# A change to a kernel

A Trainium2 kernel in raw Bass. Each change is traced through the code before it is run; then its result is given, and at the end why.

## The inputs

The reference program's inputs, by name, type and shape:

~~~text
L0_attn_a_x: float32 [8, 1024, 128]
L0_attn_a_Wqkv: float32 [384, 128]
L0_attn_a_bqkv: float32 [384]
L0_attn_a_gq: float32 [128]
L0_attn_a_gk: float32 [128]
L0_attn_a_Wout: float32 [128, 128]
L0_attn_a_bout: float32 [128]
L0_attn_a_gout: float32 [128]
L0_attn_b_time_decay: float32 [128]
L0_attn_b_time_first: float32 [128]
L0_attn_b_time_mix_k: float32 [1, 1, 128]
L0_attn_b_time_mix_v: float32 [1, 1, 128]
L0_attn_b_time_mix_r: float32 [1, 1, 128]
L0_attn_b_Wk: float32 [128, 128]
L0_attn_b_Wv: float32 [128, 128]
L0_attn_b_Wr: float32 [128, 128]
L0_attn_b_Wo: float32 [128, 128]
L0_ffn_Wr: float32 [8, 128]
L0_ffn_br: float32 [8]
L0_ffn_Wl1: float32 [8, 128, 512]
L0_ffn_bl1: float32 [8, 512]
L0_ffn_Wl2: float32 [8, 256, 128]
L0_ffn_bl2: float32 [8, 128]
L0_ffn_biases_N: float32 [8]
~~~

## The kernel

This version passes the check below. Parts that the changes do not touch are left out, as marked.

~~~python
from contextlib import ExitStack
import concourse.bass as bass
from concourse import mybir
F32 = mybir.dt.float32
F32R = mybir.dt.float32r
BF16 = mybir.dt.bfloat16
I32 = mybir.dt.int32
U32 = mybir.dt.uint32
ALU = mybir.AluOpType
ACT = mybir.ActivationFunctionType
AX = mybir.AxisListType
P = 128
BATCH, SEQ, D = 8, 1024, 128
TOKENS = BATCH * SEQ
TPC = 4
CHUNK = TPC * P
HALVES = SEQ // CHUNK
# ... lines 18 to 20 left out
NE, TOPK, HID = 8, 2, 256
HCH = HID // P
ROW_W = D + 2
NO_RESULT = TOKENS * TOPK
XPARTS = 2
XROWS = XPARTS * P
REGION = TOKENS + XROWS
STEP = 8
XTILES = -(-(TOKENS * TOPK // XROWS + NE - 1) // STEP) * STEP
LOADED = XTILES + STEP
RES_W = D + HEADS
BT = HALVES * TPC
# ... lines 33 to 42 left out
K_TILE = K_PART + 1
K_TOKEN = K_TILE + LOADED
K_ALL = K_TOKEN + TILES
V_DECAY, V_FIRST, V_MIXK, V_MIXV, V_MIXR = range(5)
def program(nc, x, cosine, sine, consts, w_qkv, w_out, g_qk, g_qk_swapped, g_out, bias_cols, w_router,
            router_rows, w_up, w_down, up_bias, down_bias, channel, w_k, w_v, w_r, w_o, out):
    with ExitStack() as ctx:
        def sb(name, shape, dt=F32):
            return ctx.enter_context(nc.sbuf_tensor(name, shape, dt))
        def sem(name):
            return ctx.enter_context(nc.semaphore(name))
        def sem2(name):
            return [sem(f"{name}{c}") for c in range(HALVES)]
# ... lines 56 to 59 left out
        queue_dram = dram("queue_dram", [NE * REGION, ROW_W])
        result_dram = dram("result_dram", [NO_RESULT + P + STEP, D])
        split_dram = dram("split_dram", [3, B_ALL], BF16)
        k_sb = sb("k_sb", [P, K_ALL])
# ... lines 64 to 93 left out
        tail_rows = sb("tail_rows", [P, ROW_W])
        ident = k_sb[:, K_ID:K_ID + P]
        halves = lambda name, shape, dt=F32: [sb(f"{name}{c}", shape, dt) for c in range(HALVES)]
        xin = halves("xin", [P, TPC, D])
        xold = halves("xold", [P, TPC, D])
        xsum = xold
# ... lines 100 to 106 stand in the diff
        rstd = halves("rstd", [P, TPC])
        shift = halves("shift", [P, TPC])
        shift2 = halves("shift2_", [P, TPC])
        stats2 = halves("stats2_", [P, TPC, 6])
        moment2 = halves("moment2_", [P, TPC, 2])
        dev2 = halves("dev2_", [P, TPC])
        rstd2 = halves("rstd2_", [P, TPC])
        hffn_t = halves("hffn_t", [P, CHUNK])
        qkv = halves("qkv", [P, TPC, 3 * D + 1])
# ... lines 116 to 125 left out
        sumsq = halves("sumsq", [P, 2, TPC])
        qk_dev = halves("qk_dev", [P, 2, TPC])
        qk_rstd = halves("qk_rstd", [P, 2, TPC])
        state = sb("state", [P, RES_W])
        den_a = halves("den_a", [P, TPC, HEADS])
        rden = halves("rden", [P, TPC, HEADS])
        out_sum = halves("out_sum", [P, TPC])
        out_dev = halves("out_dev", [P, TPC])
        out_rstd = halves("out_rstd", [P, TPC])
        score = sb("score", [P, BT, NE])
        biased = sb("biased", [P, BT, NE])
        top8 = sb("top8", [P, BT, 8])
        top_at = sb("top_at", [P, BT, 8], U32)
        top_f = sb("top_f", [P, BT, TOPK])
        onehot = sb("onehot", [P, BT, TOPK, NE])
        member = sb("member", [P, BT, NE], BF16)
        seen = sb("seen", [P, NE], BF16)
        seen_new = sb("seen_new", [P, NE])
# ... lines 144 to 150 stand in the diff
        big = flat(rope2).rearrange("p (t k e) -> p t k e", k=TOPK, e=NE)
        small_a = squares[:].rearrange("p a j n -> p (a j n)")[:, 0:TILES * NE].rearrange("p (t e) -> p t e", e=NE)
        past, past_j = (flat(rotated[i])[:, 0:(NE - 1) * LOADED].rearrange("p (e t) -> p e t", e=NE - 1) for i in range(2))
        cos_sb, sin_sb = (flat(rotated[i]).rearrange("p (t d) -> p t d", d=D) for i in range(2))
        top_all = sb("top_all", [P, TILES])
        gate_w = sb("gate_w", [P, TILES, TOPK])
        gate_sum = sb("gate_sum", [P, TILES])
        gate_all = sb("gate_all", [P, TILES, TOPK])
        count = sb("count", [P, NE])
        count_i = sb("count_i", [P, NE], I32)
        ntile_i = sb("ntile_i", [P, NE], I32)
# ... lines 162 to 166 left out
        tail_i = sb("tail_i", [P, NE], I32)
        last_row = sb("last_row", [P, 1])
        expert_all = sb("expert_all", [P, LOADED])
# ... lines 170 to 176 stand in the diff
        gate = sb("gate", [P, BT * TOPK])
        gate4 = sb("gate4", [P, RING * TPC * TOPK])
        final_out = xsum + xmid
# ... lines 180 to 186 left out
        hmix_t = halves("hmix_t", [P, CHUNK])
        qf, attn = halves("qf", [P, TPC, D]), halves("attn", [P, TPC, D])
        qf_t, attn_t = halves("qf_t", [P, CHUNK]), halves("attn_t", [P, CHUNK])
# ... lines 190 to 202 left out
        banks = ctx.enter_context(nc.psum_tensor("banks", [P, 8, CHUNK], F32))
        bank = [banks[:, i, :] for i in range(8)]
        tiles4 = lambda a: a.rearrange("p (j n) -> p j n", j=TPC)
        ps_half = [bank[0], bank[1]]
# ... lines 207 to 211 left out
        ps_score = ps_small[:, 0:BT * NE].rearrange("p (j e) -> p j e", e=NE)
        ps_rank = ps_small[:, 64:64 + BT * NE].rearrange("p (j e) -> p j e", e=NE)
# ... lines 214 to 216 left out
        pair = lambda i: banks[:, i:i + 2, :].rearrange("p a n -> p (a n)")
        ps_r = pair(0)
        ps_turn3 = bank[3]
        ps_k, ps_v = pair(4), pair(6)
# ... lines 221 to 224 left out
        x_loaded, xold_loaded, x_stored = sem2("x_loaded"), sem2("xold_loaded"), sem2("x_stored")
        var_ready, dev_ready, h_ready, h_turned, ht_ready = (
            sem2("var_ready"), sem2("dev_ready"), sem2("h_ready"), sem2("h_turned"), sem2("ht_ready"))
        qkv_done, qkv_taken, qkdev_ready, qkrstd_ready, rotated_ready = (
            sem("qkv_done"), sem("qkv_taken"), sem2("qkdev_ready"), sem2("qkrstd_ready"), sem2("rotated_ready"))
        kf_ready, qf_ready, qf_turned, qft_ready = sem2("kf_ready"), sem2("qf_ready"), sem2("qf_turned"), sem2("qft_ready")
        vk_ready, state_ready, res_ready = sem("vk_ready"), sem("state_ready"), sem("res_ready")
        attn_ready, attn_turned, attnt_ready = sem2("attn_ready"), sem2("attn_turned"), sem2("attnt_ready")
        out_ready, outdev_ready, xres_ready = sem2("out_ready"), sem2("outdev_ready"), sem2("xres_ready")
        scale_ready, scale2_ready = sem2("scale_ready"), sem2("scale2_ready")
        var2_ready, dev2_ready, h2_ready, h2_turned, h2t_ready = (
# ... lines 236 to 242 stand in the diff
        xtile_in = [sem(f"xtile_in{i}") for i in range(STEP)]
        hi_ready, lo_ready = sem("hi_ready"), sem("lo_ready")
# ... lines 245 to 249 left out
        results_in, place_taken = sem2("results_in"), sem("place_taken")
        gates_ready, gate_taken, weighted, first_added, xsum_ready = (
            sem("gates_ready"), sem("gate_taken"), sem2("weighted"), sem2("first_added"), sem2("xsum_ready"))
# ... lines 253 to 256 left out
        xold_copied = sem2("xold_copied")
        rwkv_ready, mixed_ready = sem2("rwkv_ready"), sem2("mixed_ready")
# ... lines 259 to 262 left out
        def rows(dram_ap, chunk):
            return dram_ap[bass.ds(chunk * CHUNK, CHUNK), :].rearrange("(j p) d -> p j d", p=P)
        FIRST, SECOND = 0, 1
# ... lines 266 to 271 stand in the diff
                skip_runtime_bounds_check_because="the table's entries are clamped where they are made")[1]
        def round_of(t, i, before, dmas=1):
            if isinstance(t, int):
                return (t // STEP + 1 + before) * (16 * dmas)
            return (t - i % STEP) * (16 * dmas // STEP) + 16 * dmas * (1 + before)
        def stored_before(t, i, f):
            return round_of(t, i, f * (XTILES // STEP) - 1, XPARTS) + 16
        FIRST_USED = [(k_sb[:], consts), (wqkv_sb[:], w_qkv)]
# ... lines 280 to 285 left out
        def _(sp):
            sp.dma_start(bias_sb[:], bias_cols).then_inc(bias_in, 16)
            for c in range(HALVES):
                sp.dma_start(xin[c][:], rows(x, c)).then_inc(x_loaded[c], 16)
            for group, loaded in ((FIRST_USED, consts_in), (ROPE, rope_in), (WEIGHTS, weights_in)):
                for dst, src in group:
                    sp.dma_start(dst, src).then_inc(loaded, 16)
            for c in range(HALVES):
                sp.dma_start(xold[c][:], rows(x, c)).then_inc(xold_loaded[c], 16)
            for dst, src in EXPERTS:
                sp.dma_start(dst, src).then_inc(experts_in, 16)
            def load_results(chunk, dst, loaded):
                rows_of = result_dram[bass.ds(chunk * (CHUNK * TOPK), CHUNK * TOPK), :]
                sp.dma_start(dst.rearrange("p (j k) d -> p j k d", k=TOPK),
                             rows_of.rearrange("(j p k) d -> p j k d", p=P, k=TOPK)).then_inc(loaded, 16)
            def store(c, m, dst, row):
                sp.wait_ge(xres_ready[c], m)
                sp.dma_start(rows(dst, row * HALVES + c), xres[c][:]).then_inc(x_stored[c], 16)
            def tails(f):
                sp.wait_ge(tail_ready, f + 1)
                for e in range(NE):
                    row = sp.value_load(tail_i[0:1, e:e + 1], min_val=0, max_val=NE * REGION - XROWS)
                    sp.dma_start(queue_dram[bass.ds(row, XROWS), :].rearrange("(h p) w -> p h w", p=P),
                                 tail_rows[:, None, :].to_broadcast([P, XPARTS, ROW_W])).then_inc(tails_queued, 16)
# ... lines 310 to 316 stand in the diff
                    row = sp.value_load(tile_row[0:1, bass.ds(t, 1)], min_val=0, max_val=NE * REGION - XROWS)
                    sp.dma_start(xtile[i][:], queue_dram[bass.ds(row, XROWS), :].rearrange("(h p) w -> p h w", p=P)).then_inc(xtile_in[i], 16)
                for t in range(STEP):
                    load(t, t)
                with sp.Fori(0, XTILES // STEP) as n:
                    for i in range(STEP):
                        sp.wait_ge(gated_ready, n * STEP + (i + 1 + f * N_GATE))
                        load(n * STEP + (i + STEP), i)
                for i in range(STEP):
                    sp.wait_ge(xtile_in[i], 16 * (LOADED // STEP) * (f + 1))
                    sp.wait_ge(y_stored[i], 16 * (XPARTS * (XTILES // STEP) * (f + 1) + 1))
                if f == FIRST:
                    for c in range(HALVES):
                        load_results(c, back_x[c], results_in[c])
            def next_residual(m):
                for c in range(HALVES):
                    store(c, m, x1_dram, m - 1)
                    sp.dma_start(xold[c][:], rows(x, m * HALVES + c)).then_inc(xold_loaded[c], 16)
            for c in range(HALVES):
                sp.wait_ge(h_ready[c], 1)
                sp.dma_start(xin[c][:], rows(x, HALVES + c)).then_inc(x_loaded[c], 16)
            with sp.Fori(1, BATCH - 1) as m:
                for c in range(HALVES):
                    sp.wait_ge(h_ready[c], m + 1)
                    sp.dma_start(xin[c][:], rows(x, m * HALVES + (HALVES + c))).then_inc(x_loaded[c], 16)
                next_residual(m)
            next_residual(BATCH - 1)
            for c in range(HALVES):
                store(c, BATCH, x1_dram, BATCH - 1)
                sp.wait_ge(x_stored[c], 16 * (BATCH + 1))
                sp.dma_start(xin[c][:], rows(x1_dram, c)).then_inc(x_loaded[c], 16)
            experts(FIRST)
            def load_sums(m):
                for c in range(HALVES):
                    sp.wait_ge(xsum_ready[c], m)
                    sp.dma_start(xin[c][:], rows(x1_dram, m * HALVES + c)).then_inc(x_loaded[c], 16)
                    load_results(m * HALVES + c, back_x[c], results_in[c])
            load_sums(1)
            with sp.Fori(BATCH + 1, 2 * BATCH - 1) as m:
# ... lines 356 to 360 left out
            for c in range(HALVES):
                store(c, 2 * BATCH, x3_dram, BATCH - 1)
                sp.wait_ge(x_stored[c], 16 * (2 * BATCH + 1))
            sp.dma_start(up_raw, w_up).then_inc(experts_in, 16)
            for chunk in range(CHUNKS):
                sp.dma_start(final_x[chunk], rows(x3_dram, chunk)).then_inc(final_x_in, 16)
            experts(SECOND)
            def load_final(i, chunk):
                load_results(chunk, final_y[i], final_in[i])
            def store_final(i, chunk):
                sp.dma_start(rows(out, chunk), final_out[i][:]).then_inc(out_stored[i], 16)
            for i in range(RING):
                load_final(i, i)
            with sp.Fori(1, CHUNKS // RING) as n:
                for i in range(RING):
                    sp.wait_ge(final_ready, n * RING + (i + 1 - RING))
                    load_final(i, n * RING + i)
                    store_final(i, n * RING + (i - RING))
            for i in range(RING):
                sp.wait_ge(final_ready, CHUNKS - RING + i + 1)
                store_final(i, CHUNKS - RING + i)
            for i in range(RING):
# ... lines 383 to 398 stand in the diff
                        pool.wait_ge(ytile_ready, n * STEP + (i + 1 + f * N_BACK))
                        pool.sem_inc(place_taken, 1)
                        for h in range(XPARTS):
                            nc.gpsimd.indirect_dma_start(
                                result_dram, bass.IndirectOffsetOnAxis(ap=result_row[i][:, h:h + 1], axis=0),
# ... lines 404 to 407 left out
            pool.wait_ge(split_out, 3 * 16)
            pool.wait_ge(rows_zero, 1)
# ... lines 410 to 422 stand in the diff
                pool.wait_ge(weighted[c], m)
                y = back_x[c].rearrange("p (j k) d -> p j k d", k=TOPK)
# ... lines 425 to 427 left out
            def next_sums(m):
                for c in range(HALVES):
                    pool.wait_ge(xold_copied[c], m)
                    pool.wait_ge(h_ready[c], m + BATCH)
                    pool.sem_inc(place_taken, 1)
                    combine(c, m + 1)
            for c in range(HALVES):
                combine(c, 1)
# ... lines 436 to 444 stand in the diff
            step = [0]
            def begin():
# ... lines 447 to 455 left out
            def normalise(c, ready, count, src, rstd, shift, dst, normed):
                act.wait_ge(ready[c], count)
                for j in range(TPC):
                    last = nc.scalar.activation(dst[c][:, j, 0:D], src[c][:, j, :], ACT.Identity, bias=shift[c][:, j:j + 1], scale=rstd[c][:, j:j + 1])
                last.then_inc(normed[c], 1)
            def copy_turned(c, m, done, src, dst, ready):
                act.wait_ge(done[c], m)
                nc.scalar.activation(dst, src, ACT.Copy).then_inc(ready[c], 1)
            def empty_qkv(m, tiles):
                for tile in tiles:
                    c, j = divmod(tile, TPC)
                    act.wait_ge(qkv_done, m * BT + (tile + 1 - BT))
                    nc.scalar.activation(qkv[c][:, j, 0:3 * D], ps_qkv[j % 2][:, 0:3 * D], ACT.Copy).then_inc(qkv_taken, 1)
            def norms(c, m):
                act.wait_ge(qkv_taken, m * BT + ((c + 1) * TPC - BT))
# ... lines 471 to 476 left out
            def out_norms(c, m):
                act.wait_ge(out_ready[c], m)
# ... lines 479 to 491 left out
            def attention(done, turned, ahead):
                both = range(HALVES)
                begin()
                if turned is not None:
                    scale_relu(0, turned)
                if done is not None:
                    for c in both:
                        copy_turned(c, done, attn_turned, ps_half[c], attn_t[c][:], attnt_ready)
                if turned is not None:
                    copy_turned(0, turned, qf_turned, ps_turn[0], qf_t[0][:], qft_ready)
                    scale_relu(1, turned)
                if ahead is not None:
                    for c in both:
                        deviations(c, ahead, var_ready, moment, dev, dev_ready)
                if done is not None:
                    for c in both:
                        out_norms(c, done)
                if turned is not None:
                    copy_turned(1, turned, qf_turned, ps_turn[1], qf_t[1][:], qft_ready)
                if ahead is not None:
                    for c in both:
                        copy_turned(c, ahead, h_turned, ps_turn[c], hmix_t[c][:], ht_ready)
                    empty_qkv(ahead, range(0, 3))
                if done is not None:
                    for c in both:
                        deviations(c, done, var2_ready, moment2, dev2, dev2_ready)
                if ahead is not None:
                    empty_qkv(ahead, range(3, BT))
                if done is not None:
                    for c in both:
                        copy_turned(c, done, h2_turned, ps_half[c], hffn_t[c][:], h2t_ready)
                if ahead is not None:
                    for c in both:
                        norms(c, ahead)
# ... lines 526 to 531 left out
            def experts(f):
                def silu_up(t, i):
                    act.wait_ge(up_ready, t + (2 + f * N_UP))
                    at = (i + 1) % 2
# ... lines 536 to 541 left out
                def weights(t, i, e):
                    nc.scalar.activation(tile_up[i % 2][:, 0, :], up_hi[:, bass.ds(e * (2 * HID), 2 * HID)].bitcast(F32), ACT.Copy).then_inc(whi_ready, 1)
# ... lines 544 to 559 left out
            def weigh(y, g, done, first=0, step=1):
                for at in range(first, TPC * TOPK, step):
                    last = nc.scalar.activation(y[:, at, :], y[:, at, :], ACT.Copy, scale=g[:, at:at + 1])
                last.then_inc(done, 1)
            def weight(m):
                nc.scalar.activation(gate[:].rearrange("p (j k) -> p j k", k=TOPK),
                                     gate_all[:, bass.ds(m * BT - BT, BT), :], ACT.Copy).then_inc(gate_taken, 1)
# ... lines 567 to 571 left out
            def weight_final(n):
                nc.scalar.activation(gate4[:].rearrange("p (j k) -> p j k", k=TOPK),
                                     gate_all[:, bass.ds(n * (RING * TPC) - RING * TPC, RING * TPC), :], ACT.Copy).then_inc(gate_taken, 1)
# ... lines 575 to 579 left out
            def way_in(m):
# ... lines 581 to 584 left out
                for c in range(HALVES):
                    act.wait_ge(h_turned[c], m)
                    nc.scalar.activation(hseq[:, 1 + c * CHUNK:1 + (c + 1) * CHUNK], ps_turn3, ACT.Copy).then_inc(ht_ready[c], 1)
            def keep_sums(m, before):
                for c in range(HALVES):
                    act.wait_ge(xsum_ready[c], m)
                    if before is not None:
                        act.wait_ge(mixed_ready[c], before)
# ... lines 593 to 603 left out
            def mixing(m, ahead, weighed):
                both = range(HALVES)
                if ahead:
# ... lines 607 to 609 left out
                for c in both:
                    act.wait_ge(mixed_ready[c], m - BATCH)
                    act.wait_ge(x_stored[c], m * 16)
                    nc.scalar.activation(xres[c][:], tiles4(ps_half[c]), ACT.Copy).then_inc(xres_ready[c], 1)
                if ahead:
                    keep_sums(m - (BATCH - 1), m - BATCH)
# ... lines 616 to 623 stand in the diff
                    exponentials(m - (BATCH - 1))
            attention(None, None, 1)
            attention(None, 1, 2)
            with act.Fori(1, BATCH - 1) as m:
                attention(m, m + 1, m + 2)
            attention(BATCH - 1, BATCH, None)
            attention(BATCH, None, None)
            plan(FIRST)
            experts(FIRST)
# ... lines 633 to 638 left out
            with act.Fori(BATCH + 1, 2 * BATCH - 1) as m:
# ... lines 640 to 642 left out
            plan(SECOND)
            experts(SECOND)
            act.wait_ge(gates_ready, 2)
            with act.Fori(1, CHUNKS // RING + 1) as n:
                weight_final(n)
        @block.tensor
        def _(pe):
            def turn(dst, src):
                for j in range(TPC):
                    last = nc.tensor.transpose(dst[:, j * P:(j + 1) * P], src[:, j, 0:D], ident)
                return last
            def bias(dst, column, width, stop):
                return nc.tensor.matmul(dst, ones_bf[:], bias_rows[:, bass.ds(column, width)], start=False, stop=stop)
            def read_state(m):
                pe.wait_ge(state_ready, m)
                for c in range(HALVES):
                    pe.wait_ge(qft_ready[c], m)
                    for j in range(TPC):
                        q = qf_t[c][:, j * P:(j + 1) * P]
                        nc.tensor.matmul(tiles4(ps_half[c])[:, j, :], q, state[:, 0:D], start=True, stop=True)
                        last = nc.tensor.matmul(ps_den[c][:, j, :], q, state[:, D:RES_W], start=True, stop=True)
                last.then_inc(res_ready, 1)
            def project_qkv(m):
                for tile in range(BT):
# ... lines 667 to 669 left out
                    if tile >= 2 or not (isinstance(m, int) and m == 1):
                        pe.wait_ge(qkv_taken, m * BT + (tile - 1 - BT))
                    dst = ps_qkv[j % 2][:, 0:3 * D]
                    nc.tensor.matmul(dst, hmix_t[c][:, j * P:(j + 1) * P], wqkv_sb[:], start=True, stop=False)
                    bias(dst, B_QKV, 3 * D, True).then_inc(qkv_done, 1)
# ... lines 675 to 681 left out
            def project_out(c, m):
                pe.wait_ge(attnt_ready[c], m)
                for j in range(TPC):
                    dst = tiles4(ps_half[c])[:, j, :]
# ... lines 686 to 694 stand in the diff
                    for j in range(TPC):
                        last = nc.tensor.matmul(ps_score[:, c * TPC + j, :], hffn_t[c][:, j * P:(j + 1) * P], wrouter_sb[:],
                                                start=True, stop=True)
                last.then_inc(score_ready, 1)
            def ranks(m):
                pe.wait_ge(member_ready, m)
                nc.tensor.matmul(ps_rank, tri_bf[:], member[:], start=True, stop=False)
                for j in range(BT - 1):
                    nc.tensor.matmul(ps_rank[:, j + 1:, :], ones_bf[:],
# ... lines 704 to 710 stand in the diff
                    pe.wait_ge(qf_ready[c], turned)
                    turn(ps_turn[c], qf[c]).then_inc(qf_turned[c], 1)
                if done is not None:
                    for c in both:
                        pe.wait_ge(attn_ready[c], done)
                        turn(ps_half[c], attn[c]).then_inc(attn_turned[c], 1)
                if turned is not None:
                    take_keys(0)
                if done is not None:
                    for c in both:
                        project_out(c, done)
                if turned is not None:
                    take_keys(1)
                if ahead is not None:
                    for c in both:
                        pe.wait_ge(h_ready[c], ahead)
                        if turned is not None:
                            pe.wait_ge(qft_ready[c], turned)
                        turn(ps_turn[c], hmix[c]).then_inc(h_turned[c], 1)
# ... lines 730 to 736 stand in the diff
                if done is not None:
                    ranks(done)
# ... lines 739 to 741 left out
            def experts(f):
                def up(t, i):
# ... lines 744 to 746 left out
                    at = (i + 1) % 2
                    for h in range(2 * HCH):
                        cols = slice(h * P, (h + 1) * P)
                        hi, lo = (tile_up[at][:, part, cols] for part in range(2))
                        nc.tensor.matmul(ps_up[at][:, h, :], hi, xt_parts[at][:, 0, :], start=True, stop=False)
                        nc.tensor.matmul(ps_up[at][:, h, :], hi, xt_parts[at][:, 1, :], start=False, stop=False)
                        last = nc.tensor.matmul(ps_up[at][:, h, :], lo, xt_parts[at][:, 0, :], start=False, stop=True)
                    last.then_inc(up_ready, 1)
                def turn_x(t, i):
                    slot = (i + 3) % STEP
                    pe.wait_ge(xtile_in[slot], round_of(t + 3, i + 3, f * (LOADED // STEP)))
                    for part in range(XPARTS):
                        last = nc.tensor.transpose(ps_xt[(i + 3) % 2][:, part * P:(part + 1) * P], xtile[slot][:, part, 0:D], ident)
                    last.then_inc(xtile_turned, 1)
                def down(t, i, e):
                    pe.wait_ge(gated_ready, t + (1 + f * N_GATE))
                    for part in range(XPARTS):
# ... lines 764 to 781 left out
            def turn_in(m):
                for c in range(HALVES):
# ... lines 784 to 786 left out
                    turn(ps_turn3, hmix[c]).then_inc(h_turned[c], 1)
            def project(dst, i, halves=range(HALVES)):
                for c in halves:
# ... lines 790 to 797 left out
            def mixing(m, ahead):
                both = range(HALVES)
                pe.wait_ge(er_ready, m - BATCH)
                for c in both:
                    pe.wait_ge(xold_copied[c], m - BATCH)
                    nc.tensor.matmul(ps_half[c], ident, xmid[c][:].rearrange("p j d -> p (j d)"), start=True, stop=False)
                if ahead:
                    turn_in(m + 1)
                    mix_keys(m + 1)
                for c in both:
                    pe.wait_ge(rwkv_ready[c], m - BATCH)
                    for j in range(TPC):
                        tile = slice(c * CHUNK + j * P, c * CHUNK + (j + 1) * P)
                        done = nc.tensor.matmul(tiles4(ps_half[c])[:, j, :], rwkv[:, tile], wo_sb[:], start=False, stop=(j == TPC - 1))
                    done.then_inc(mixed_ready[c], 1)
# ... lines 813 to 819 stand in the diff
                ranks(m)
                if ahead:
                    project(ps_r, 2, (1,)).then_inc(r_ready, 1)
            pe.wait_ge(consts_in, 16 * len(FIRST_USED))
            for c in range(HALVES):
                pe.wait_ge(h_ready[c], 1)
                turn(ps_turn[c], hmix[c]).then_inc(h_turned[c], 1)
            pe.wait_ge(setup_done, 1)
            pe.wait_ge(rows_in, 16)
# ... lines 829 to 838 stand in the diff
            mix_keys(BATCH + 1)
            project(ps_v, 1).then_inc(v_ready, 1)
            project(ps_r, 2).then_inc(r_ready, 1)
            with pe.Fori(BATCH + 1, 2 * BATCH) as m:
                mixing(m, True)
            mixing(2 * BATCH, False)
            plan(SECOND)
            experts(SECOND)
        @block.vector
        def _(dve):
# ... lines 849 to 891 left out
            def scales_for_experts(m):
                scales(m, moment2, dev2_ready, dev2, rstd2, shift2, scale2_ready)
            def normalise(m, src, moment, dev_ready, dev, rstd, dst, ready):
                inverted = []
                for c in both:
                    dve.wait_ge(dev_ready[c], m)
                    inverted.append(mark(nc.vector.reciprocal(rstd[c][:], dev[c][:])))
                for c in both:
                    need(inverted[c])
                    for j in range(TPC):
                        last = nc.vector.tensor_scalar(dst[c][:, j, 0:D], src[c][:, j, :], moment[c][:, j, 0:1], rstd[c][:, j:j + 1],
                                                       ALU.subtract, ALU.mult)
# ... lines 904 to 918 stand in the diff
                nc.vector.tensor_copy(score_all[:, bass.ds(at, BT), :], score[:])
                for j in range(BT):
                    last = nc.vector.max(top8[:, j, :], biased[:, j, :])
                settle(last)
                for j in range(BT):
                    last = nc.vector.max_index(top_at[:, j, :], top8[:, j, :], biased[:, j, :])
                settle(last)
                settle(nc.vector.tensor_copy(top_f[:], top_at[:, :, 0:TOPK]))
                settle(nc.vector.tensor_tensor(
                    onehot[:], top_f[:, :, :, None].to_broadcast([P, BT, TOPK, NE]),
# ... lines 929 to 937 stand in the diff
                dve.wait_ge(place_step, m * PLACE_STEPS - 2)
                nc.vector.tensor_tensor(seen[:], seen[:], seen_new[:], ALU.add).then_inc(seen_ready, 1)
                nc.vector.tensor_tensor(picked[:], onehot[:], place8[:, :, None, :].to_broadcast([P, BT, TOPK, NE]), ALU.mult).then_inc(place_step, 1)
# ... lines 941 to 947 stand in the diff
                settle(nc.vector.tensor_copy(count[:], ps_count))
                nc.vector.memset(seen[:], 0.0)
                nc.vector.tensor_scalar(tail_f[:], count[:], k_sb[:, K_PART:K_PART + 1], None, ALU.add)
                settle(nc.vector.tensor_scalar(count_i[:], count[:], float(XROWS - 1), None, ALU.add))
                nc.vector.tensor_tensor(tail_f[:], tail_f[:], k_sb[:, K_REGION:K_REGION + NE], ALU.add)
# ... lines 953 to 957 left out
                nc.vector.tensor_scalar(jump[:], ntile[:], -float(XROWS), float(REGION), ALU.mult, ALU.add)
                settle(nc.vector.tensor_scalar(last_row[:], count[:, NE - 1:NE], float((NE - 1) * REGION), None, ALU.add))
                tile_at = k_sb[:, K_TILE:K_TILE + LOADED]
# ... lines 961 to 972 left out
                if f == FIRST:
                    nc.vector.tensor_scalar(w_sb[:], exp_decay[:], -1.0, None, ALU.mult)
                settle(nc.vector.tensor_tensor(big, onehot_all[:], small_a[:, :, None, :].to_broadcast([P, TILES, TOPK, NE]), ALU.mult))
# ... lines 976 to 978 left out
                nc.vector.tensor_tensor(gate_all[:], gate_w[:], gate_sum[:, :, None].to_broadcast([P, TILES, TOPK]), ALU.mult).then_inc(gates_ready, 1)
# ... lines 980 to 984 left out
            def experts(f):
# ... lines 986 to 991 left out
                def gate(t, i):
                    dve.wait_ge(silu_ready, t + (2 + f * N_UP))
                    at = (i + 1) % 2
# ... lines 995 to 998 left out
                def split_x(t, i, e):
                    nc.vector.tensor_copy(tile_bias[(i + 3) % STEP][:], up_bias_sb[:, bass.ds(e * (2 * HCH), 2 * HCH)])
                    dve.wait_ge(xhi_ready, t + (4 + f * N_TURN))
                    at = (i + 3) % 2
                    nc.vector.tensor_tensor(xt_parts[at][:, 1, :], ps_xt[at], xt_parts[at][:, 0, :].bitcast(F32),
                                            ALU.subtract).then_inc(xlo_ready, 1)
                def weights(t, i, e):
                    nc.vector.tensor_copy(tile_up[i % 2][:, 1, :], up_lo[:, bass.ds(e * (2 * HID), 2 * HID)].bitcast(F32)).then_inc(wlo_ready, 1)
                def add_bias(t, i, e):
                    dve.wait_ge(y_ready, t + (1 + f * N_BACK))
                    dve.wait_ge(y_stored[i], stored_before(t, i, f))
                    nc.vector.tensor_tensor(ytile[i][:], ps_y[i % 2].rearrange("p (h d) -> p h d", d=D),
                                            down_bias_sb[:, bass.ds(e * D, D)][:, None, :].to_broadcast([P, XPARTS, D]), ALU.add).then_inc(ytile_ready, 1)
# ... lines 1012 to 1034 left out
            def rotate(c, m):
                dve.wait_ge(qkv_taken, m * BT + ((c + 1) * TPC - BT))
                at = slice(c * TPC, (c + 1) * TPC)
# ... lines 1038 to 1045 left out
            def divide(m):
# ... lines 1047 to 1052 left out
                for c in both:
                    need(settled[c])
                    nc.vector.tensor_tensor(heads(attn[c][:]), heads(tiles4(ps_half[c])),
                                            rden[c][:, :, :, None].to_broadcast([P, TPC, HEADS, DH]), ALU.mult).then_inc(attn_ready[c], 1)
            def residual(m):
                scaled = []
                for c in both:
                    dve.wait_ge(outdev_ready[c], m)
                    settle(nc.vector.reciprocal(out_rstd[c][:], out_dev[c][:]))
                    for j in range(TPC):
                        last = nc.vector.scalar_tensor_tensor(onorm[c][:, j, :], tiles4(ps_half[c])[:, j, :], out_rstd[c][:, j:j + 1],
                                                              gout_sb[:], ALU.mult, ALU.mult)
                    scaled.append(mark(last))
                for c in both:
                    dve.wait_ge(x_stored[c], m * 16)
                    dve.wait_ge(xold_loaded[c], m * 16)
                    need(scaled[c])
                    nc.vector.tensor_tensor(xres[c][:], onorm[c][:], xold[c][:], ALU.add).then_inc(xres_ready[c], 1)
# ... lines 1071 to 1077 stand in the diff
                    divide(done)
                if turned is not None:
                    rotate(1, turned)
                if ahead is not None:
                    for c in both:
                        dve.wait_ge(x_loaded[c], ahead * 16)
                    moments(xin, stats, moment, var_ready)
# ... lines 1085 to 1091 stand in the diff
                    nc.vector.tensor_scalar(state[:, D:RES_W], k_sb[:, K_HEAD:K_HEAD + HEADS], ps_vk[:, D:D + 1], None, ALU.mult).then_inc(state_ready, 1)
# ... lines 1093 to 1101 stand in the diff
                moments(xsum, stats, moment, var_ready)
            before, after = slice(0, SEQ), slice(1, 1 + SEQ)
            def maxima(row):
                dve.wait_ge(k_ready, row)
                return mark(nc.vector.tensor_tensor_scan(top[:, after], w_sb[:].to_broadcast([P, SEQ]), ps_k, top[:, 0:1], ALU.add, ALU.max))
            def exponents(row, scanned):
                need(scanned)
                settle(nc.vector.scalar_tensor_tensor(gap_past, top[:, before], w_sb[:, 0:1], ps_k, ALU.add, ALU.subtract))
                nc.vector.tensor_scalar(expo[:, 2, :], gap_past, 0.0, None, ALU.min)
                nc.vector.tensor_scalar(expo[:, 3, :], gap_past, -1.0, 0.0, ALU.mult, ALU.min).then_inc(past_expo, 1)
                nc.vector.scalar_tensor_tensor(gap, ps_k, ch_sb[:, V_FIRST:V_FIRST + 1], top[:, before],
# ... lines 1113 to 1125 left out
            def outputs(row, num_done, den_done):
                need(num_done)
                num_done = mark(nc.vector.tensor_tensor(y_num, expo[:, 0, :], num[:, before], ALU.mult))
                need(den_done)
                den_done = mark(nc.vector.tensor_tensor(y_den, expo[:, 0, :], den[:, before], ALU.mult))
# ... lines 1131 to 1140 left out
            def mixing(m, ahead, two_ahead):
                scans = states(m - BATCH)
                own_values(m - BATCH)
                if ahead:
                    scales_in(m + 1)
                outputs(m - BATCH, *scans)
                if ahead:
# ... lines 1148 to 1150 left out
                moments(xres, stats2, moment2, var2_ready)
                scales_for_experts(m)
                if ahead:
# ... lines 1154 to 1164 stand in the diff
            moments(xin, stats, moment, var_ready)
            nc.vector.memset(ones_bf[:], 1.0)
            nc.vector.memset(tail_rows[:, 0:D], 0.0)
            nc.vector.memset(tail_rows[:, D + 1:ROW_W], -1.0)
# ... lines 1169 to 1171 left out
            nc.vector.tensor_scalar(tail_rows[:, D:D + 1], k_sb[:, K_PART:K_PART + 1], float(NO_RESULT), None, ALU.add)
            nc.vector.tensor_copy(tri_bf[:], k_sb[:, K_TRI:K_TRI + P]).then_inc(setup_done, 1)
# ... lines 1174 to 1192 left out
            for c in range(HALVES):
                dve.sem_inc(x_stored[c], 16)
            for i in range(RING):
                dve.sem_inc(out_stored[i], 16)
# ... lines 1197 to 1206 stand in the diff
            way_in_moments(BATCH + 1)
            scales_in(BATCH + 1)
            exponents(1, maxima(1))
# ... lines 1210 to 1212 left out
            with dve.Fori(BATCH + 1, 2 * BATCH - 1) as m:
# ... lines 1214 to 1216 left out
            plan(SECOND)
            experts(SECOND)
            dve.wait_ge(final_x_in, 16 * CHUNKS)
            for chunk in range(CHUNKS):
                n, i = divmod(chunk, RING)
                y = final_y[i].rearrange("p (j k) d -> p j k d", k=TOPK)
# ... lines 1223 to 1231 left out
def kernel(**inputs):
# ... lines 1233 to 1240 left out
    at = lambda name: a["L0_attn_a_" + name]
# ... lines 1242 to 1285 left out
~~~

## The check

Each version is built for the chip and then run in the instruction-level simulator with its race detector on. The run must end, and the outputs must be finite and agree with the reference within bounds. A version can fail by a data race, a semaphore race, a deadlock, NaN or inf, wrong values, a read of memory that it has not written, or a refusal by the build. The simulator fills memory that was never written with NaN and refuses most reads of bytes that still belong to an earlier tile. The race detector takes semaphore waits and drains, with what follows from them, as order. Queue order serves between TensorE's matmuls and transposes, except in the row-tile case below; on another engine it does not order a compute instruction's write after an earlier compute instruction's read, whatever the distance. It also counts as data races, when nothing orders them, two engines on one PSUM bank and 32-partition quadrant, reads included; two matmuls from different row tiles of one tiling mode into one bank and quadrant; and two Pool instructions in which different Q7 cores both read or both write the same 16 partitions, the cores being counted from each operand's start partition. A wait on an engine's compute instruction covers its earlier compute instructions. Most reads of SBUF or PSUM bytes last written under another tensor's name are refused, padding included.

## Change 1, to the kernel above

~~~diff
--- before.py
+++ after.py
@@ -100,7 +100,8 @@
         xmid = halves("xmid", [P, TPC, D])
         xres = halves("xres", [P, TPC, D])
         hmix = halves("hmix", [P, TPC, D])
-        hffn = halves("hffn", [P, TPC, ROW_W])
+        xtiles = sb("xtiles", [P, STEP * XPARTS, ROW_W])
+        hffn = [halves("hffn", [P, TPC, ROW_W]), [xtiles[:, c * TPC:(c + 1) * TPC, :] for c in range(HALVES)]]
         stats = halves("stats", [P, TPC, 6])
         moment = halves("moment", [P, TPC, 2])
         dev = halves("dev", [P, TPC])
@@ -144,7 +145,7 @@
         place8 = sb("place8", [P, BT, NE])
         picked = sb("picked", [P, BT, TOPK, NE])
         place_f = sb("place_f", [P, BT, TOPK])
-        place_i = sb("place_i", [P, BT * TOPK], I32)
+        place_i = [sb(f"place_i{s}", [P, BT * TOPK], I32) for s in range(2)]
         score_all = sb("score_all", [P, TILES, NE])
         onehot_all = sb("onehot_all", [P, TILES, TOPK, NE])
         flat = lambda a: a[:].rearrange("p j n -> p (j n)")
@@ -170,7 +171,7 @@
         row_f, row_g = (out_squares[:].rearrange("p j n -> p (j n)")[0:1, i * LOADED:(i + 1) * LOADED] for i in range(2))
         tile_row = sb("tile_row", [1, LOADED], I32)
         tile_expert = sb("tile_expert", [1, LOADED], I32)
-        xtile = [sb(f"xtile{i}", [P, XPARTS, ROW_W]) for i in range(STEP)]
+        xtile = [xtiles[:, i * XPARTS:(i + 1) * XPARTS, :] for i in range(STEP)]
         result_row = [sb(f"result_row{i}", [P, XPARTS], I32) for i in range(STEP)]
         ytile = [sb(f"ytile{i}", [P, XPARTS, D]) for i in range(STEP)]
         back_x = [qkv[c][:].rearrange("p j n -> p (j n)")[:, 0:TPC * TOPK * D].rearrange("p (m d) -> p m d", d=D) for c in range(HALVES)]
@@ -236,7 +237,7 @@
             sem2("var2_ready"), sem2("dev2_ready"), sem2("h2_ready"), sem2("h2_turned"), sem2("h2t_ready"))
         score_ready, member_ready, rank_ready = sem("score_ready"), sem("member_ready"), sem("rank_ready")
         place_ready = sem("place_ready")
-        queued = sem2("queued")
+        queued = [sem2(f"queued{s}_") for s in range(2)]
         seen_ready, count_ready, tail_ready, tails_queued = (
             sem("seen_ready"), sem("count_ready"), sem("tail_ready"), sem("tails_queued"))
         table_ready, gate_in, gate_exp = sem("table_ready"), sem("gate_in"), sem("gate_exp")
@@ -266,6 +267,8 @@
         N_TURN, N_WEIGHTS, N_UP, N_GATE, N_BACK = (XTILES + ahead for ahead in (3, 2, 1, 1, 0))
         PLACE_STEPS = 3
         SCATTERS = 16 * TPC * TOPK
+        def queued_by(batches):
+            return batches * SCATTERS + 16
         def read(engine, entries, largest):
             return nc.values_load_multi_w_load_instructions(
                 entries, engines=[engine], min_val=0, max_val=largest,
@@ -310,7 +313,8 @@
             def experts(f):
                 tails(f)
                 for c in range(HALVES):
-                    sp.wait_ge(queued[c], 16 + SCATTERS * BATCH * (f + 1))
+                    sp.wait_ge(queued[0][c], queued_by(BATCH // 2 + f * BATCH))
+                    sp.wait_ge(queued[1][c], queued_by(BATCH // 2))
                 sp.wait_ge(tails_queued, 16 * NE * (f + 1))
                 sp.wait_ge(table_ready, f + 1)
                 def load(t, i):
@@ -383,16 +387,34 @@
                 sp.wait_ge(out_stored[i], 16 * (CHUNKS // RING + 1))
         @block.gpsimd
         def _(pool):
-            def scatter(m):
+            def pace(m, pair):
+                if pair == 1:
+                    pool.wait_ge(attn_turned[1], m + 1)
+                elif pair == 2:
+                    pool.wait_ge(out_ready[0], m + 1)
+                elif pair == 3:
+                    pool.wait_ge(out_ready[1], m + 1)
+                elif pair == 4:
+                    pool.wait_ge(h_turned[1], m + 3)
+                elif pair == 5:
+                    pool.wait_ge(qkv_done, m * BT + (2 * BT + 3))
+                elif pair == 6:
+                    pool.wait_ge(qkv_done, m * BT + (2 * BT + 6))
+                elif pair == 7:
+                    pool.wait_ge(h2_turned[0], m + 1)
+            def scatter(m, s, paced):
                 pool.wait_ge(place_ready, m)
                 pool.sem_inc(place_taken, 1)
                 for c in range(HALVES):
                     for j in range(TPC):
+                        if paced and c + j:
+                            pace(m, c * TPC + j)
+                            pool.sem_inc(place_taken, 1)
                         for k in range(TOPK):
                             at = (c * TPC + j) * TOPK + k
                             nc.gpsimd.indirect_dma_start(
-                                queue_dram, bass.IndirectOffsetOnAxis(ap=place_i[:, at:at + 1], axis=0),
-                                hffn[c][:, j, :], None).then_inc(queued[c], 16)
+                                queue_dram, bass.IndirectOffsetOnAxis(ap=place_i[s][:, at:at + 1], axis=0),
+                                hffn[s][c][:, j, :], None).then_inc(queued[s][c], 16)
             def experts(f):
                 with pool.Fori(0, XTILES // STEP) as n:
                     for i in range(STEP):
@@ -410,13 +432,15 @@
             pool.dma_start(bias_rows[0:3, :], split_dram).then_inc(rows_in, 16)
             pool.wait_ge(setup_done, 1)
             for c in range(HALVES):
-                pool.dma_start(queue_dram[bass.ds((c + 1) * REGION - 1, 1), :], tail_rows[0:1, :]).then_inc(queued[c], 16)
+                for s in range(2):
+                    pool.dma_start(queue_dram[bass.ds((2 * s + c + 1) * REGION - 1, 1), :], tail_rows[0:1, :]).then_inc(queued[s][c], 16)
             for i in range(STEP):
                 pool.dma_start(result_dram[bass.ds(NO_RESULT + P + i, 1), :], tail_rows[0:1, 0:D]).then_inc(y_stored[i], 16)
             pool.wait_ge(experts_in, 16 * len(EXPERTS))
             nc.gpsimd.tensor_copy(up_hi[:], up_raw).then_inc(hi_ready, 1)
-            with pool.Fori(1, BATCH + 1) as m:
-                scatter(m)
+            with pool.Fori(0, BATCH // 2) as n:
+                scatter(n * 2 + 1, 1, False)
+                scatter(n * 2 + 2, 0, False)
             experts(FIRST)
             def combine(c, m):
                 pool.wait_ge(x_loaded[c], m * 16 + 16 * BATCH)
@@ -436,9 +460,9 @@
             next_sums(1)
             with pool.Fori(BATCH + 1, 2 * BATCH - 1) as m:
                 next_sums(m - (BATCH - 1))
-                scatter(m)
-            scatter(2 * BATCH - 1)
-            scatter(2 * BATCH)
+                scatter(m, 0, False)
+            scatter(2 * BATCH - 1, 0, False)
+            scatter(2 * BATCH, 0, False)
             experts(SECOND)
         @block.scalar
         def _(act):
@@ -616,8 +640,8 @@
                 for c in both:
                     deviations(c, m, var2_ready, moment2, dev2, dev2_ready)
                 for c in both:
-                    act.wait_ge(queued[c], m * SCATTERS + (16 - SCATTERS))
-                    normalise(c, scale2_ready, m - BATCH, xres, rstd2, shift2, hffn, h2_ready)
+                    act.wait_ge(queued[0][c], queued_by(m - (1 + BATCH // 2)))
+                    normalise(c, scale2_ready, m - BATCH, xres, rstd2, shift2, hffn[0], h2_ready)
                 for c in both:
                     copy_turned(c, m, h2_turned, ps_half[c], hffn_t[c][:], h2t_ready)
                 if ahead:
@@ -686,9 +710,9 @@
                     nc.tensor.matmul(dst, attn_t[c][:, j * P:(j + 1) * P], wout_sb[:], start=True, stop=False)
                     last = bias(dst, B_OUT, D, True)
                 last.then_inc(out_ready[c], 1)
-            def turn_for_router(c, m):
+            def turn_for_router(c, m, s):
                 pe.wait_ge(h2_ready[c], m)
-                turn(ps_half[c], hffn[c]).then_inc(h2_turned[c], 1)
+                turn(ps_half[c], hffn[s][c]).then_inc(h2_turned[c], 1)
             def scores(m):
                 for c in range(HALVES):
                     pe.wait_ge(h2t_ready[c], m)
@@ -704,7 +728,7 @@
                                      member[:, j:j + 1, :].to_broadcast([P, BT - 1 - j, NE]), start=False, stop=False)
                 nc.tensor.matmul(ps_rank, ones_bf[:], seen[:, None, :].to_broadcast([P, BT, NE]),
                                  start=False, stop=True).then_inc(rank_ready, 1)
-            def attention(done, turned, ahead):
+            def attention(done, turned, ahead, s=0):
                 both = range(HALVES)
                 def take_keys(c):
                     keys_values(c, turned)
@@ -730,7 +754,7 @@
                     project_qkv(ahead)
                 if done is not None:
                     for c in both:
-                        turn_for_router(c, done)
+                        turn_for_router(c, done, s)
                     scores(done)
                 if turned is not None:
                     read_state(turned)
@@ -813,7 +837,7 @@
                 if ahead:
                     project(ps_v, 1).then_inc(v_ready, 1)
                 for c in both:
-                    turn_for_router(c, m)
+                    turn_for_router(c, m, 0)
                 scores(m)
                 if ahead:
                     project(ps_r, 2, (0,))
@@ -829,10 +853,11 @@
             project_qkv(1)
             pe.wait_ge(weights_in, 16 * len(WEIGHTS))
             attention(None, 1, 2)
-            with pe.Fori(1, BATCH - 1) as m:
-                attention(m, m + 1, m + 2)
-            attention(BATCH - 1, BATCH, None)
-            attention(BATCH, None, None)
+            with pe.Fori(0, BATCH // 2 - 1) as n:
+                attention(n * 2 + 1, n * 2 + 2, n * 2 + 3, 1)
+                attention(n * 2 + 2, n * 2 + 3, n * 2 + 4, 0)
+            attention(BATCH - 1, BATCH, None, 1)
+            attention(BATCH, None, None, 0)
             plan(FIRST)
             experts(FIRST)
             turn_in(BATCH + 1)
@@ -904,15 +929,16 @@
                     last.then_inc(ready[c], 1)
             def normalise_in(m):
                 normalise(m, xin, moment, dev_ready, dev, rstd, hmix, h_ready)
-            def normalise_for_experts(m):
-                for c in both:
-                    dve.wait_ge(queued[c], m * SCATTERS + (16 - SCATTERS))
-                normalise(m, xres, moment2, dev2_ready, dev2, rstd2, hffn, h2_ready)
-            def choose(m, f):
+            def normalise_for_experts(m, s, before):
+                for c in both:
+                    dve.wait_ge(queued[s][c], queued_by(before))
+                normalise(m, xres, moment2, dev2_ready, dev2, rstd2, hffn[s], h2_ready)
+            def choose(m, f, s):
                 at = m * BT - (1 + f * BATCH) * BT
                 for c in both:
-                    dve.wait_ge(queued[c], m * SCATTERS + (16 - SCATTERS))
-                    nc.vector.tensor_copy(hffn[c][:, :, D], k_sb[:, bass.ds(at + (K_TOKEN + c * TPC), TPC)])
+                    if f == SECOND:
+                        dve.wait_ge(queued[0][c], queued_by(m - (1 + BATCH // 2)))
+                    nc.vector.tensor_copy(hffn[s][c][:, :, D], k_sb[:, bass.ds(at + (K_TOKEN + c * TPC), TPC)])
                 dve.wait_ge(score_ready, m)
                 settle(nc.vector.tensor_tensor(score[:], ps_score, rows_sb[:, None, 0:NE].to_broadcast([P, BT, NE]), ALU.add))
                 settle(nc.vector.tensor_tensor(biased[:], score[:], rows_sb[:, None, NE:2 * NE].to_broadcast([P, BT, NE]), ALU.add))
@@ -929,9 +955,9 @@
                     k_sb[:, None, None, K_IOTA:K_IOTA + NE].to_broadcast([P, BT, TOPK, NE]), ALU.is_equal))
                 nc.vector.tensor_tensor(member[:], onehot[:, :, 0, :], onehot[:, :, 1, :], ALU.add).then_inc(member_ready, 1)
                 for c in both:
-                    nc.vector.tensor_copy(hffn[c][:, :, D + 1], top_f[:, c * TPC:(c + 1) * TPC, 1])
+                    nc.vector.tensor_copy(hffn[s][c][:, :, D + 1], top_f[:, c * TPC:(c + 1) * TPC, 1])
                 nc.vector.tensor_copy(onehot_all[:, bass.ds(at, BT), :, :], onehot[:])
-            def place(m):
+            def place(m, s):
                 dve.wait_ge(rank_ready, m)
                 nc.vector.tensor_reduce(seen_new[:], member[:].rearrange("p j e -> p e j"), AX.X, ALU.add)
                 nc.vector.tensor_tensor(place8[:], ps_rank, k_sb[:, None, K_REGION:K_REGION + NE].to_broadcast([P, BT, NE]), ALU.add).then_inc(place_step, 1)
@@ -941,7 +967,7 @@
                 dve.wait_ge(place_step, m * PLACE_STEPS - 1)
                 nc.vector.tensor_reduce(place_f[:], picked[:], AX.X, ALU.add).then_inc(place_step, 1)
                 dve.wait_ge(place_step, m * PLACE_STEPS)
-                nc.vector.tensor_copy(place_i[:], place_f[:].rearrange("p j k -> p (j k)")).then_inc(place_ready, 1)
+                nc.vector.tensor_copy(place_i[s][:], place_f[:].rearrange("p j k -> p (j k)")).then_inc(place_ready, 1)
             def plan(f):
                 begin()
                 dve.wait_ge(count_ready, f + 1)
@@ -1071,7 +1097,7 @@
                 for c in both:
                     dve.wait_ge(xres_ready[c], m)
                 moments(xres, stats2, moment2, var2_ready)
-            def attention(done, turned, ahead):
+            def attention(done, turned, ahead, s=0, before=0):
                 if turned is not None:
                     invert_norms(turned)
                 if done is not None:
@@ -1085,7 +1111,7 @@
                     normalise_in(ahead)
                 if done is not None:
                     residual(done)
-                    normalise_for_experts(done)
+                    normalise_for_experts(done, s, before)
                 if turned is not None:
                     dve.wait_ge(vk_ready, turned)
                     nc.vector.tensor_tensor(state[:, 0:D], ps_vk[:, 0:D], k_sb[:, K_BLOCK:K_BLOCK + P], ALU.mult)
@@ -1093,9 +1119,9 @@
                 if ahead is not None:
                     rotate(0, ahead)
                 if done is not None:
-                    choose(done, FIRST)
+                    choose(done, FIRST, s)
                     begin()
-                    place(done)
+                    place(done, s)
             def way_in_moments(m):
                 for c in both:
                     dve.wait_ge(xsum_ready[c], m - BATCH)
@@ -1154,11 +1180,11 @@
                     exponents(m - (BATCH - 1), scanned)
                 if two_ahead:
                     way_in_moments(m + 2)
-                choose(m, SECOND)
+                choose(m, SECOND, 0)
                 begin()
                 if ahead:
                     weighted_values(m - (BATCH - 1))
-                place(m)
+                place(m, 0)
             begin()
             for c in both:
                 dve.wait_ge(x_loaded[c], 16)
@@ -1197,10 +1223,11 @@
             begin()
             attention(None, 1, 2)
             begin()
-            with dve.Fori(1, BATCH - 1) as m:
-                attention(m, m + 1, m + 2)
-            attention(BATCH - 1, BATCH, None)
-            attention(BATCH, None, None)
+            with dve.Fori(0, BATCH // 2 - 1) as n:
+                attention(n * 2 + 1, n * 2 + 2, n * 2 + 3, 1, n)
+                attention(n * 2 + 2, n * 2 + 3, n * 2 + 4, 0, n)
+            attention(BATCH - 1, BATCH, None, 1, BATCH // 2 - 1)
+            attention(BATCH, None, None, 0, BATCH // 2 - 1)
             plan(FIRST)
             experts(FIRST)
             begin()
~~~

### Trace

1. Hunks in order.
 - `hffn` becomes two sets. Set 0 keeps `halves("hffn")`; set 1 is `xtiles[:, c*4:(c+1)*4, :]` of the new `xtiles [P, 16, 130]`.
 - `place_i` becomes two tensors.
 - `xtile[i]` becomes `xtiles[:, 2i:2i+2, :]`.
 - `queued` becomes two pairs of semaphores, with the helper `queued_by(b) = 128*b + 16`.
 - SP `experts` waits on both sets.
 - Pool gets `pace`, `scatter(m, s, paced)`, four start DMAs and a loop of two batches a trip.
 - ACT waits on `queued[0]` in the second phase.
 - PE passes `s` to `turn_for_router`, and its loop holds two attentions.
 - DVE passes `s` and `before` to the normaliser, and `s` to `choose` and `place`; `choose` drops its FIRST wait; the loop holds two attentions.

2. Shapes and names. The eight old `xtile{i}` of 2×130 floats become one tensor of 16×130 floats, the same bytes. The growth is one `place_i` of 16 int32 per partition, so no space sum is needed. `STEP`, `XPARTS` and `halves` exist above the `hffn` line. Each view keeps the partition dim first, so `turn`'s `src[:, j, 0:D]` and the DMA forms index the same shapes. Two more semaphores stay, on the printed lists, within the 256 on the core, of which some are reserved; some lists are left out.

3. Loop indices. PE and DVE run n=0,1,2 with `done` = 1,2 | 3,4 | 5,6, `turned` one more and `ahead` two more (last 8). Then `attention(7, 8, None, 1)` and `attention(8, None, None, 0)` follow. ACT still runs m=1..6 and the tails 7, 8. Pool runs n=0..3: batches 1..8, odd with s=1, even with s=0. All four streams agree on parity. The new expressions are multiples and sums of a loop variable, the form already used in `n * STEP + (i + ...)`.

4. Do the `queued` counts match the waits? Each scatter adds 4×2×16 = 128 to each `queued[s][c]`, above the initial 16. Batch 1 (s=1, before=0) waits 16; batch 2 (s=0, before=0) waits 16. Batches 3 and 4 (n=1) wait 144, one earlier batch of their set. Batches 7 and 8 (before=3) wait 400, after 1,3,5 or 2,4,6. SP FIRST waits `queued_by(4)` = 528 on both sets: four batches each. Second phase m=9 waits `queued_by(9-5)` = 528 and m=16 waits `queued_by(11)` = 1424. SP SECOND waits `queued_by(12)` = 1552, and 4+8 = 12 batches have used set 0. Every target is reachable.

5. Can one of those waits be met by mixed increments? Each target is the total of everything issued so far on that semaphore. The next scatter of that set needs `place_ready` for its batch, which DVE raises in `place` after its own `queued[s]` wait in `normalise_for_experts`. In the second phase ACT's wait precedes `h2_ready`, so `score_ready`, so `place_ready`. The initial 16 on `queued[0]` is waited at batch 2, before `place_ready` 2 lets set 0 scatter. No partial count passes.

6. Buffer reuse of `hffn[s]`. Batch 3 writes `hffn[1]` after `dve.wait_ge(queued[1][c], 144)`, so batch 1's DMA reads are done. PE's read of batch 1 preceded `h2_turned`, then ACT's copy, then `score_ready`, which DVE waited on in `choose`. The removed FIRST wait in `choose` guarded the columns D and D+1. DVE has already waited the same count in the same attention, before `choose`, with no scatter of that set in between. Closed by the wait in `normalise_for_experts`.

7. Is `place_i[s]` overwritten while indices are read? `place(3, 1)` follows the wait for 144, which covers all of batch 1's gathers of indices. `place(m, 0)` in the second phase follows `choose`'s `queued[0]` wait. Batch 9 in particular waits 528 on set 0, covering batch 8. Set 1 is not written again. This closes.

8. The old wait on the immediately preceding batch also ordered other things. Single buffers `place_f`, `picked`, `place8` and `top_f` now see batch m without a wait for scatter m-1. For `place_f`, copy m-1 reads it and `tensor_reduce` m writes it. Before the reduce stands `dve.wait_ge(place_step, m * PLACE_STEPS - 1)`, met only by `picked` of batch m. A wait on an engine's compute instruction covers its earlier compute instructions, so copy m-1 is included. `picked` and `place8` are ordered by the same `place_step` waits and by the `settle` calls in `choose`. `member` and `seen` go by `rank_ready` and `place_step`. The write of `xres` is ordered after the earlier normalise through `h2_ready` and `score_ready`.

9. Aliasing of set 1 with `xtile[0..3]`. The first `load(t, t)` follows SP's waits on `queued[1][c]` ≥ 528 for both halves, so all scatters from set 1 have read. DVE's writes and PE's turns precede those through `place_ready`. After that nobody writes `hffn[1]`, since phase two uses `hffn[0]` only. Both views carry the name `xtiles`, so no foreign-name read arises.

10. Is there a DRAM race in `queue_dram`? The start DMAs write rows `(2s+c+1)*REGION-1`, the last rows of regions 0 to 3. Previously batch 1's scatter came after both start DMAs; now no wait on `queued[0]` comes before it. Queue positions stay below TOKENS in a region, and REGION-1 is TOKENS+255, so the rows are distinct. Batches m and m+1 may now scatter at the same time, but ranks carry `seen`, so their rows differ, as for the sixteen unordered scatters within a batch. Against the tail writes, `tail_ready` comes after DVE waited on both sets, so all four start DMAs are complete.

11. `begin()` on DVE resets its marks before `place` in every attention, and `place` uses `place_step` rather than marks. Two attentions per body therefore each start afresh. The body of `begin` is left out.

12. Does Pool deadlock or run out? `paced` is False at every call, so `pace` never emits a wait and `place_taken` gets the same number of increments. More scatters may be in flight at once, up to two batches. The Trainium skill warns, in its page on debugging hangs, that too many descriptors on the Pool queue can hang. The printed lines give no ring limit to set against 32 scatters of 128 rows.

13. Weighing. The riskiest new access is the reuse of `xtiles` as `hffn[1]`. It is closed by `sp.wait_ge(queued[1][c], queued_by(BATCH // 2))` and, between batches, by `queued_by(before)`. The single `place_f` is held by `place_step`. No printed line leads to a fault, so the forecast is that the version passes, with the left-out lines as the remaining doubt.

Verdict before the run: it passes the check (chance of passing: 83 in 100).

### Result

The version passed the check.

## Why change 1 passed

A near version failed with a semaphore race:

~~~text
SemaphoreRace: DVE (I-4532) waits for semaphore $178 queued0 >= 16, which can be met by Pool (I-1246) (incremented it to 16) and also by Pool (I-1254) (incremented it to 144): on hardware the wait may pass after either.
~~~

From that version to this one (the hunks that bear on the fault; 4 others are left out):

~~~diff
--- before.py
+++ after.py
@@ -238,5 +238,5 @@
         score_ready, member_ready, rank_ready = sem("score_ready"), sem("member_ready"), sem("rank_ready")
         place_ready = sem("place_ready")
-        queued = sem2("queued")
+        queued = [sem2(f"queued{s}_") for s in range(2)]
         seen_ready, count_ready, tail_ready, tails_queued = (
             sem("seen_ready"), sem("count_ready"), sem("tail_ready"), sem("tails_queued"))
@@ -268,7 +268,6 @@
         PLACE_STEPS = 3
         SCATTERS = 16 * TPC * TOPK
-        QUEUED_FIRST = 16 + SCATTERS
-        def queued_by(m):
-            return m * SCATTERS + QUEUED_FIRST
+        def queued_by(batches):
+            return batches * SCATTERS + 16
         def read(engine, entries, largest):
             return nc.values_load_multi_w_load_instructions(
@@ -415,5 +415,5 @@
                             nc.gpsimd.indirect_dma_start(
                                 queue_dram, bass.IndirectOffsetOnAxis(ap=place_i[s][:, at:at + 1], axis=0),
-                                hffn[s][c][:, j, :], None).then_inc(queued[c], 16)
+                                hffn[s][c][:, j, :], None).then_inc(queued[s][c], 16)
             def experts(f):
                 with pool.Fori(0, XTILES // STEP) as n:
@@ -433,6 +433,6 @@
             pool.wait_ge(setup_done, 1)
             for c in range(HALVES):
-                for r in range(QUEUED_FIRST // 16):
-                    pool.dma_start(queue_dram[bass.ds((c + 1) * REGION - 1 - r, 1), :], tail_rows[0:1, :]).then_inc(queued[c], 16)
+                for s in range(2):
+                    pool.dma_start(queue_dram[bass.ds((2 * s + c + 1) * REGION - 1, 1), :], tail_rows[0:1, :]).then_inc(queued[s][c], 16)
             for i in range(STEP):
                 pool.dma_start(result_dram[bass.ds(NO_RESULT + P + i, 1), :], tail_rows[0:1, 0:D]).then_inc(y_stored[i], 16)
@@ -930,12 +930,13 @@
             def normalise_in(m):
                 normalise(m, xin, moment, dev_ready, dev, rstd, hmix, h_ready)
-            def normalise_for_experts(m, s):
-                for c in both:
-                    dve.wait_ge(queued[c], queued_by(m - 2))
+            def normalise_for_experts(m, s, before):
+                for c in both:
+                    dve.wait_ge(queued[s][c], queued_by(before))
                 normalise(m, xres, moment2, dev2_ready, dev2, rstd2, hffn[s], h2_ready)
             def choose(m, f, s):
                 at = m * BT - (1 + f * BATCH) * BT
                 for c in both:
-                    dve.wait_ge(queued[c], queued_by(m - 2) if f == FIRST else queued_by(m - 1))
+                    if f == SECOND:
+                        dve.wait_ge(queued[0][c], queued_by(m - (1 + BATCH // 2)))
                     nc.vector.tensor_copy(hffn[s][c][:, :, D], k_sb[:, bass.ds(at + (K_TOKEN + c * TPC), TPC)])
                 dve.wait_ge(score_ready, m)
@@ -1224,8 +1225,8 @@
             begin()
             with dve.Fori(0, BATCH // 2 - 1) as n:
-                attention(n * 2 + 1, n * 2 + 2, n * 2 + 3, 1)
-                attention(n * 2 + 2, n * 2 + 3, n * 2 + 4, 0)
-            attention(BATCH - 1, BATCH, None, 1)
-            attention(BATCH, None, None, 0)
+                attention(n * 2 + 1, n * 2 + 2, n * 2 + 3, 1, n)
+                attention(n * 2 + 2, n * 2 + 3, n * 2 + 4, 0, n)
+            attention(BATCH - 1, BATCH, None, 1, BATCH // 2 - 1)
+            attention(BATCH, None, None, 0, BATCH // 2 - 1)
             plan(FIRST)
             experts(FIRST)
~~~

The easiest place to break was the DVE wait that frees a set of `hffn` for reuse while the other set's scatter is still in flight. `dve.wait_ge(queued[s][c], queued_by(before))` keeps it right because each set counts on its own semaphore through `.then_inc(queued[s][c], 16)`. Its target is all that has been issued there: 16, then 144, up to 400 in FIRST. The next scatter on that semaphore needs `place_ready`, which DVE raises only after this wait.

The near version had one `queued[c]` for both sets. It primed that with `QUEUED_FIRST // 16` = 9 start DMAs, and batch 1 waited `queued_by(m - 2)` = -128 + 144 = 16. The message names increments to 16 by I-1246 and to 144 by I-1254, likely the first and ninth of those DMAs, so the wait could pass after either. One start DMA per semaphore removes that.

In later trips the shared count would also have been raised by the other set's unordered scatters (not run). The rule comes from the message. It agrees with the Trainium skill's DMA page, which says that two DMAs in flight on one semaphore can meet a wait early, and asks for one semaphore per in-flight slot.

The trace in hindsight. The forecast was right. Step 5 decided it: each target equals every increment issued so far on that semaphore, and the next scatter waits for `place_ready`. Steps 6, 7 and 9 carry it to `hffn`, `place_i` and `xtiles`. Recounted, 16, 144, 400, 528, 1424 and 1552 hold.

Step 11 is false in "before `place` in every attention": `begin()` stands under `if done is not None`, so `attention(None, 1, 2)` has none inside and a separate `begin()` follows it. Its "resets its marks" rests on left-out lines.

The pass settles, for the checker, the reuse of `xtiles` and the overlap of two batches' scatters. Step 12's doubt about 32 scatters in flight on the Pool queue is not settled for the chip.

To carry over. When a buffer that DMAs read is doubled so that two batches are in flight, give each copy its own completion semaphore and check that every wait's target, the priming increments included, is the total issued on it before the wait, or that each increment the target does not count is ordered after the wait or after the increments it counts.
